# A change to a kernel

A Trainium2 kernel in raw Bass. Each change is traced through the code before it is run; then its result is given, and at the end why.

## The inputs

From the reference program:

~~~python
kernel_name = 'mk_adj_ffn_d1_adj_r2_b4e8ac'
~~~

The reference program's inputs, by name, type and shape:

~~~text
x: float32 [128, 64, 128]
adj: float32 [128, 64, 64]
L0_gnn_W_rel: float32 [128, 128]
L0_gnn_b_rel: float32 [128]
L0_gnn_W_root: float32 [128, 128]
L0_gnn_ln_gamma: float32 [128]
L0_gnn_ln_beta: float32 [128]
L0_ffn_Wg: float32 [8, 128]
L0_ffn_bg: float32 [8]
L0_ffn_W1: float32 [8, 512, 128]
L0_ffn_b1: float32 [8, 512]
L0_ffn_W2: float32 [8, 128, 512]
L0_ffn_b2: float32 [8, 128]
~~~

## The kernel

This version passes the check below. Parts that the changes do not touch are left out, as marked.

~~~python
import concourse.bass as bass
import concourse.mybir as mybir
from contextlib import ExitStack
F32 = mybir.dt.float32
F16 = mybir.dt.float16
I32 = mybir.dt.int32
ACT = mybir.ActivationFunctionType
ALU = mybir.AluOpType
AXX = mybir.AxisListType.X
P = 128
E = 8
HID = 512
C = HID // P
TILES = 64
GT = 4
GW = GT * P
NQ = TILES // GT
GS = (8, 16, 16, 16, 8)
G = len(GS)
T0 = [sum(GS[:g]) for g in range(G + 1)]
Q0 = [t // GT for t in T0]
NB = [s + E - 1 for s in GS]
P0 = [sum(NB[:g]) for g in range(G + 1)]
NP = P0[G]
TM, NBM = max(GS), max(NB)
BW = 2 * P
CW = 2 * BW
CH = [(g, p, min(2, P0[g + 1] - p)) for g in range(G) for p in range(P0[g], P0[g + 1], 2)]
C0 = [[c[0] for c in CH].index(g) for g in range(G)] + [len(CH)]
CB = [next(i for i, c in enumerate(CH) if c[1] <= p < c[1] + c[2]) for p in range(NP)]
XR, YR = 4, 3
EPS = 1e-5
XS = 4.0
W1S = 32.0
W2S = 64.0
HS = XS * W1S
YS = HS * W2S
NEG = -3.0e38
K_ID, K_ONE, K_M, K_E, K_BREL, K_BG, K_DESC, K_FIRST, K_GAM, K_BET, K_END = (
    0, 128, 256, 384, 512, 640, 648, 656, 656 + NBM, 657 + NBM, 658 + NBM)
H_ID, H_NEG, H_NEG2, H_TRI, H_ONE, H_B2M, H_END = 0, 128, 256, 384, 512, 640, 768
START = {6: 4, 7: 7, 8: 10, 9: 13, 10: 20, 11: 24, 12: 28, 13: 32, 14: 41, 15: 45}
STATS = {2: 1, 3: 15, 4: 37}
ROUTE = {2: 19, 3: 38, 4: 51}
COMBINE = {0: 30, 1: 32, 2: 66, 3: 68, 4: 70, 5: 72, 6: 90, 7: 92, 8: 94, 9: 96}
def turns(n, j, ring):
    return len(range(j, n, ring))
def group_of(n, starts):
    return max(g for g in range(G) if starts[g] <= n)
def build(nc, x, adj, wgn, w1, w2, b1, b2, kf, kh, out):
    ctx = ExitStack()
    with ctx:
        def sb(name, shape, dt=F32):
            return ctx.enter_context(nc.sbuf_tensor(name, shape, dt))
        def pb(name, dt=F32):
            return ctx.enter_context(nc.psum_tensor(name, [P, 512], dt))
        def sem(name):
            return ctx.enter_context(nc.semaphore(name))
        rows = [nc.dram_tensor(f"rows{b}", [BW * (NBM + 1), P], F32, kind="Internal").ap() for b in range(2)]
        yrows = [nc.dram_tensor(f"yrows{g}", [BW * NB[g], P], F32, kind="Internal").ap() for g in range(G)]
        KF = sb("KF", [P, K_END])
        KH = sb("KH", [P, H_END], F16)
        WGN = sb("WGN", [P, 2 * P + E])
        WF = sb("WF", [P, 2 * P + E])
        AF = sb("AF", [P, P])
        X = sb("X", [P, TILES * P])
        ADJ = sb("ADJ", [P, 4 * GW])
        YG = [sb("YG0", [P, 2 * TM * P]), sb("YG1", [P, 2 * TM * P])]
        W1H = sb("W1H", [P, E * HID], F16)
        W1L = sb("W1L", [P, E * HID], F16)
        W2H = sb("W2H", [P, E * HID], F16)
        W2L = sb("W2L", [P, E * HID], F16)
        B2 = sb("B2", [P, E * P], F16)
        N4 = sb("N4", [P, 4 * GW])
        T4 = sb("T4", [P, 4 * GW])
        U4 = sb("U4", [P, 4 * GW])
        SCI, SHI = sb("SCI", [P, 2 * TILES]), sb("SHI", [P, 2 * TILES])
        SC1 = sb("SC1", [P, TILES])
        SCO, SHO = sb("SCO", [P, TILES]), sb("SHO", [P, TILES])
        STI, STO = sb("STI", [P, TM * 6]), sb("STO", [P, 2 * GT * 6])
        MEANI, MDIFI, VARI = sb("MEANI", [P, TM]), sb("MDIFI", [P, TM]), sb("VARI", [P, TM])
        MEANO, MDIFO, VARO = sb("MEANO", [P, 2 * GT]), sb("MDIFO", [P, 2 * GT]), sb("VARO", [P, 2 * GT])
        RAI, RTI = sb("RAI", [P, 2 * TM]), sb("RTI", [P, 2 * TM])
        RAO, RTO = sb("RAO", [P, 2 * GT]), sb("RTO", [P, 2 * GT])
        XHL = sb("XHL", [P, 2 * TM * 2 * P], F16)
        LG = sb("LG", [P, TILES * E])
        LG2 = sb("LG2", [P, TM * E])
        M1, M2, KM = sb("M1", [P, TM]), sb("M2", [P, TM]), sb("KM", [P, TM])
        EQ = sb("EQ", [P, TM * E])
        OH = sb("OH", [P, 2 * TM * E])
        DM, EX, DEN = sb("DM", [P, TM]), sb("EX", [P, TM]), sb("DEN", [P, TM])
        PR = sb("PR", [P, 2 * TILES])
        MK = sb("MK", [P, E * TM], F16)
        TOT, SC, POS = sb("TOT", [P, E * TM]), sb("SC", [P, E * TM]), sb("POS", [P, E * TM])
        CNT = sb("CNT", [P, E])
        CNI, PADI = sb("CNI", [P, E], I32), sb("PADI", [P, E], I32)
        PADF, PEND, SHF = sb("PADF", [P, E]), sb("PEND", [P, E]), sb("SHF", [P, E])
        SLF = sb("SLF", [P, 2 * TM])
        IDX = sb("IDX", [P, 2 * TILES], I32)
        BEF = sb("BEF", [1, NBM * (E - 1)])
        BES = sb("BES", [1, NBM])
        BEI = sb("BEI", [1, NP], I32)
        IDLE = sb("IDLE", [P, 1])
        B1F, B1H, B1L = sb("B1F", [P, E * HID // P]), sb("B1H", [P, E * HID // P], F16), sb("B1L", [P, E * HID // P], F16)
        XT = sb("XT", [P, XR * 2 * CW], F16)
        YB = sb("YB", [P, YR * CW])
        HH = sb("HH", [P, 2 * C * BW], F16)
        HL = sb("HL", [P, 2 * C * BW], F16)
        B2F, BT = HL[:, :].bitcast(F32), HH[:, 0:E * P]
        ZW = 2 * (NBM + 1) * P // 4
        ZERO = XT[:, 0:2 * ZW].bitcast(F32)
        PH = [pb(f"PH{k}") for k in range(4)]
        PY = pb("PY")
        PA, PB, PC = pb("PA"), pb("PB"), pb("PC")
        WB = PA, PB, PH[0], PH[1], PH[2], PC, PY, PH[3]
        def banks(n):
            if n >= Q0[2]:
                return PA, PB, PC
            a, b = ((PA, PB), PH[0:2], (PY, PH[3]), (PH[2], PC), (PA, PB), PH[0:2])[n]
            return a, b, b
        kf_in, wgn_in, kh_in = sem("kf_in"), sem("wgn_in"), sem("kh_in")
        x_in = [sem(f"x_in{g}") for g in range(G)]
        adj_zero, adj_in = sem("adj_zero"), [sem(f"adj_in{k}") for k in range(4)]
        w1_in, w2_in, b1_in, b2_in = sem("w1_in"), sem("w2_in"), sem("b1_in"), sem("b2_in")
        zero_made, zero_out = sem("zero_made"), [sem("zero_out0"), sem("zero_out1")]
        fold_made, fold_done, wf_made = sem("fold_made"), sem("fold_done"), sem("wf_made")
        w_done, whi_made, w_rest, wlo_made = sem("w_done"), sem("whi_made"), sem("w_rest"), sem("wlo_made")
        b1hi_made, b1lo_made, b1_row = sem("b1hi_made"), sem("b1lo_made"), sem("b1_row")
        b2_zero, bt_made, b2_made = sem("b2_zero"), sem("bt_made"), sem("b2_made")
        dve_step, ones_made = sem("dve_step"), sem("ones_made")
        stats_made, sum_made = sem("stats_made"), sem("sum_made")
        h0_dve, h0_act, xn_dve, xn_act = sem("h0_dve"), sem("h0_act"), sem("xn_dve"), sem("xn_act")
        h0T_done, hT_made = sem("h0T_done"), sem("hT_made")
        u_done, u_made, conv_done, conv_read = sem("u_done"), sem("u_made"), sem("conv_done"), sem("conv_read")
        scale_made, xhi_made, xlo_made = sem("scale_made"), sem("xhi_made"), sem("xlo_made")
        xnT_done, xnT_made, score_done, score_made = sem("xnT_done"), sem("xnT_made"), sem("score_done"), sem("score_made")
        gap_made, ex_made, mask_made, rank_done = sem("gap_made"), sem("ex_made"), sem("mask_made"), sem("rank_done")
        rank_used, slots_made, experts_made = sem("rank_used"), sem("slots_made"), sem("experts_made")
        scattered = [sem(f"scattered{g}") for g in range(G)]
        xb_in = [sem(f"xb_in{j}") for j in range(XR)]
        ha_done, hb_done = sem("ha_done"), sem("hb_done")
        hia_made, hib_made, loa_made, lob_made = sem("hia_made"), sem("hib_made"), sem("loa_made"), sem("lob_made")
        y_done, y_made = sem("y_done"), sem("y_made")
        y_out = [sem(f"y_out{j}") for j in range(YR)]
        gathered = [sem(f"gathered{n}") for n in range(NQ)]
        combined, out_done = sem("combined"), sem("out_done")
        block = ctx.enter_context(nc.Block())
        def quad(t, n):
            return t[:, n % 4 * GW:(n % 4 + 1) * GW]
        def tile(t, k):
            return t[:, k * P:(k + 1) * P]
        def by_dve(n):
            return n < Q0[2] and n % 2 == 0
        def wait_normalized(engine, n, dve_sem, act_sem):
            if by_dve(n):
                engine.wait_ge(dve_sem, n // 2 + 1)
            else:
                engine.wait_ge(act_sem, n + 1 - len([k for k in range(n) if by_dve(k)]))
        def hi_lo(n):
            g = group_of(n, Q0)
            t = g % 2 * TM + (n - Q0[g]) * GT
            v = XHL[:, t * 2 * P:(t + GT) * 2 * P].rearrange("p (t s d) -> p s t d", s=2, d=P)
            return v[:, 0], v[:, 1]
        def chunk_rows(ch):
            g, p, n = CH[ch]
            return g, slice((p - P0[g]) * BW, (p - P0[g] + n) * BW), n * BW
        @block.sync
        def _(sp):
            def load_adj(n):
                d = quad(ADJ, n).rearrange("p (t c) -> p t c", c=P)
                s = adj[:, n * GT * 64:(n + 1) * GT * 64].rearrange("p (t c) -> p t c", c=64)
                sp.dma_start(d[0:64, :, 0:64], s[0:64]).then_inc(adj_in[n % 4], 16)
                sp.dma_start(d[64:P, :, 64:P], s[64:P]).then_inc(adj_in[n % 4], 16)
            def load_x(g):
                a, b = T0[g] * P, T0[g + 1] * P
                sp.dma_start(X[:, a:b], x[:, a:b]).then_inc(x_in[g], 16)
            def load_rows(ch):
                g, r, w = chunk_rows(ch)
                if ch == C0[g]:
                    sp.wait_ge(scattered[g], 2 * GS[g] * 16)
                if ch >= XR:
                    sp.wait_ge(hb_done, CH[ch - XR][1] + CH[ch - XR][2])
                o = XT[:, ch % XR * 2 * CW:ch % XR * 2 * CW + 2 * w].rearrange("p (s r) -> p s r", s=2)
                sp.dma_start_transpose(o, rows[g % 2][r, :].bitcast(F16)).then_inc(xb_in[ch % XR], 16)
            def store_out(n):
                sp.wait_ge(combined, n + 1)
                sp.dma_start(out[:, n * GW:(n + 1) * GW], X[:, n * GW:(n + 1) * GW]).then_inc(out_done, 16)
            def zero_rows(b):
                sp.wait_ge(zero_made, 1)
                sp.dma_start(rows[b].rearrange("(p n b) d -> p n (b d)", p=P, n=4),
                             ZERO.unsqueeze(1).to_broadcast([P, 4, ZW])).then_inc(zero_out[b], 16)
            load_x(0)
            sp.dma_start(KF[:, :], kf[:, :]).then_inc(kf_in, 16)
            sp.dma_start(WGN[:, :], wgn[:, :]).then_inc(wgn_in, 16)
            sp.wait_ge(adj_zero, 1)
            load_adj(0)
            load_adj(1)
            load_x(1)
            sp.dma_start(KH[:, :], kh[:, :]).then_inc(kh_in, 16)
            sp.dma_start(YG[0][:, :], w1[:, :]).then_inc(w1_in, 16)
            sp.dma_start(B1F[:, :], b1[:, :]).then_inc(b1_in, 16)
            load_adj(2)
            load_adj(3)
            sp.dma_start(YG[1][:, :], w2[:, :]).then_inc(w2_in, 16)
            for r in (0, 32):
                sp.dma_start(B2F[r:r + 1, :], b2[:, :]).then_inc(b2_in, 16)
# ... lines 207 to 211 left out
            sp.wait_ge(b1hi_made, 1)
            sp.dma_start(W1H[P - 1:P, :], B1H[:, :]).then_inc(b1_row, 16)
            sp.wait_ge(b1lo_made, 1)
            sp.dma_start(W1L[P - 1:P, :], B1L[:, :]).then_inc(b1_row, 16)
            for g in range(2, G):
                load_x(g)
            for b in range(2):
                sp.wait_ge(zero_out[b], 16)
            for ch in range(len(CH)):
                load_rows(ch)
                for n, at in START.items():
                    if ch == CB[at] + 2:
                        sp.wait_ge(conv_done, n - 3)
# ... lines 225 to 233 left out
        def _(pool):
# ... lines 235 to 237 left out
            def scatter(g):
                pool.wait_ge(slots_made, g + 1)
                pool.wait_ge(xlo_made, Q0[g + 1])
                pool.wait_ge(xhi_made, Q0[g + 1])
                pool.wait_ge(zero_out[g % 2], 16)
                if g >= 2:
# ... lines 244 to 252 left out
            def gather(g):
                for j in range(YR):
                    pool.wait_ge(y_out[j], 16 * turns(C0[g + 1], j, YR))
                if g >= 2:
                    pool.wait_ge(combined, Q0[g - 1])
                for t in range(GS[g]):
                    for k in range(2):
                        col = 2 * T0[g] + k * GS[g] + t
                        dst = (t * 2 + k) * P
                        nc.gpsimd.indirect_dma_start(
                            YG[g % 2][:, dst:dst + P], None, yrows[g],
                            bass.IndirectOffsetOnAxis(ap=IDX[:, col:col + 1], axis=0)).then_inc(gathered[Q0[g] + t // GT], 16)
            scatter(0)
            scatter(1)
# ... lines 267 to 277 left out
        def _(dve):
            steps = [0]
            def step(ins):
                ins.then_inc(dve_step, 1)
                steps[0] += 1
            def settle():
                dve.wait_ge(dve_step, steps[0])
            def once(ins):
                step(ins)
                settle()
            def guess(a, r, t):
                once(nc.vector.tensor_scalar(t.bitcast(I32), a.bitcast(I32), 1, None, ALU.logical_shift_right))
                once(nc.vector.tensor_scalar(r.bitcast(I32), t.bitcast(I32), -1.0, float(0x5F3759DF), ALU.mult, ALU.add))
            def newton(a, r, t):
                once(nc.vector.tensor_tensor(t, r, r, ALU.mult))
                once(nc.vector.scalar_tensor_tensor(t, t, -0.5, a, ALU.mult, ALU.mult))
                once(nc.vector.scalar_tensor_tensor(r, t, 1.5, r, ALU.add, ALU.mult))
            def moments(st, mean2, mdif, var):
                half = st.rearrange("p (k s) -> p s k", s=6)
                nc.vector.tensor_tensor(mean2, half[:, 1], half[:, 4], ALU.add)
                nc.vector.tensor_tensor(var, half[:, 2], half[:, 5], ALU.add)
                once(nc.vector.tensor_tensor(mdif, half[:, 1], half[:, 4], ALU.subtract))
                once(nc.vector.tensor_tensor(mdif, mdif, mdif, ALU.mult))
                once(nc.vector.scalar_tensor_tensor(var, mdif, P / 4.0, var, ALU.mult, ALU.add))
            def stats_in(g, i):
                if i == 0:
                    dve.wait_ge(x_in[g], 16)
                for k in range(GT * i, GT * i + GT):
                    step(nc.vector.bn_stats(STI[:, 6 * k:6 * k + 6], tile(X, T0[g] + k)))
            def scales_in_first(g):
                n = GS[g]
                settle()
                moments(STI[:, 0:6 * n], MEANI[:, 0:n], MDIFI[:, 0:n], VARI[:, 0:n])
                nc.vector.tensor_scalar(RAI[:, 0:n], VARI[:, 0:n], 1.0 / P, EPS, ALU.mult, ALU.add)
                once(nc.vector.tensor_scalar(RAI[:, n:2 * n], VARI[:, 0:n], (1.0 + EPS) / P, EPS * EPS, ALU.mult, ALU.add))
                a, r, t = RAI[:, 0:2 * n], SCI[:, 2 * T0[g]:2 * T0[g] + 2 * n], RTI[:, 0:2 * n]
                guess(a, r, t)
                newton(a, r, t)
            def scales_in_last(g):
                n, at = GS[g], 2 * T0[g]
                a, r, t = RAI[:, 0:2 * n], SCI[:, at:at + 2 * n], RTI[:, 0:2 * n]
                newton(a, r, t)
                newton(a, r, t)
                nc.vector.tensor_scalar(SC1[:, T0[g]:T0[g] + n], SCI[:, at:at + n], 1.0, None, ALU.add)
                for k in range(2):
                    ins = nc.vector.scalar_tensor_tensor(SHI[:, at + k * n:at + (k + 1) * n], MEANI[:, 0:n], -0.5,
                                                         SCI[:, at + k * n:at + (k + 1) * n], ALU.mult, ALU.mult)
                ins.then_inc(stats_made, 1)
                dve.wait_ge(stats_made, g + 1)
            def norm_in(n):
                g = group_of(n, Q0)
                if n >= 4:
                    dve.wait_ge(xnT_done, n - 3)
                    dve.wait_ge(xhi_made, n - 3)
                for k in range(GT):
                    t = n * GT + k
                    at = 2 * T0[g] + GS[g] + t - T0[g]
                    ins = nc.vector.tensor_scalar(quad(N4, n)[:, k * P:k * P + P - 1], X[:, t * P:t * P + P - 1],
                                                  SCI[:, at:at + 1], SHI[:, at:at + 1], ALU.mult, ALU.add)
                ins.then_inc(h0_dve, 1)
            def residual(n):
                dve.wait_ge(conv_done, n + 1)
                dve.wait_ge(sum_made, n + 1)
                xv = X[:, n * GW:(n + 1) * GW]
                nc.vector.scalar_tensor_tensor(xv, banks(n)[0][:, :], 0.0, xv, ALU.max, ALU.add).then_inc(conv_read, 1)
                dve.wait_ge(conv_read, n + 1)
            def stats_out(n, i):
                for k in range(GT):
                    at = 6 * (GT * i + k)
                    step(nc.vector.bn_stats(STO[:, at:at + 6], tile(X, n * GT + k)))
            def scales_out_first(n, m):
                k = GT * m
                settle()
                moments(STO[:, 0:6 * k], MEANO[:, 0:k], MDIFO[:, 0:k], VARO[:, 0:k])
                once(nc.vector.tensor_scalar(RAO[:, 0:k], VARO[:, 0:k], 1.0 / P, EPS, ALU.mult, ALU.add))
                a, r, t = RAO[:, 0:k], SCO[:, n * GT:n * GT + k], RTO[:, 0:k]
                guess(a, r, t)
                newton(a, r, t)
            def scales_out_last(n, m):
                k = GT * m
                a, r, t = RAO[:, 0:k], SCO[:, n * GT:n * GT + k], RTO[:, 0:k]
                newton(a, r, t)
                newton(a, r, t)
                nc.vector.scalar_tensor_tensor(SHO[:, n * GT:n * GT + k], MEANO[:, 0:k], -0.5, r,
                                               ALU.mult, ALU.mult).then_inc(scale_made, m)
            def norm_out(n):
                dve.wait_ge(scale_made, n + 1)
                for k in range(GT):
                    t = n * GT + k
                    ins = nc.vector.tensor_scalar(quad(N4, n)[:, k * P:k * P + P - 1], X[:, t * P:t * P + P - 1],
                                                  SCO[:, t:t + 1], SHO[:, t:t + 1], ALU.mult, ALU.add)
                ins.then_inc(xn_dve, 1)
            def split_low(n):
                dve.wait_ge(xhi_made, n + 1)
                hi, lo = hi_lo(n)
                nc.vector.scalar_tensor_tensor(lo, quad(N4, n).rearrange("p (t d) -> p t d", d=P), XS, hi,
                                               ALU.mult, ALU.subtract).then_inc(xlo_made, 1)
            def scores(n):
                dve.wait_ge(score_done, n + 1)
                src = banks(n)[0] if n < Q0[2] else PC
                nc.vector.tensor_copy(LG[:, n * GT * E:(n + 1) * GT * E], src[:, 0:GT * E]).then_inc(score_made, 1)
            def te(ap):
                return ap.rearrange("p (t e) -> p t e", e=E)
            def one_hot(m, src, top, oh):
                desc = KF[:, K_DESC:K_DESC + E].unsqueeze(1).to_broadcast([P, m, E])
                eq, km = te(EQ[:, 0:m * E]), KM[:, 0:m]
                once(nc.vector.tensor_reduce(top, te(src), AXX, ALU.max))
                once(nc.vector.tensor_tensor(eq, te(src), top.unsqueeze(2).to_broadcast([P, m, E]), ALU.is_equal))
                once(nc.vector.tensor_tensor(eq, eq, desc, ALU.mult))
                once(nc.vector.tensor_reduce(km, eq, AXX, ALU.max))
                once(nc.vector.tensor_tensor(te(oh), eq, km.unsqueeze(2).to_broadcast([P, m, E]), ALU.is_equal))
            def hots(m):
                return OH[:, 0:m * E], OH[:, TM * E:TM * E + m * E]
            def route_first(g):
                m = GS[g]
                dve.wait_ge(score_made, Q0[g + 1])
                one_hot(m, LG[:, T0[g] * E:T0[g + 1] * E], M1[:, 0:m], hots(m)[0])
            def route_second(g):
                m = GS[g]
                o1, o2 = hots(m)
                once(nc.vector.scalar_tensor_tensor(LG2[:, 0:m * E], o1, NEG, LG[:, T0[g] * E:T0[g + 1] * E], ALU.mult, ALU.add))
                one_hot(m, LG2[:, 0:m * E], M2[:, 0:m], o2)
                nc.vector.tensor_tensor(MK[:, 0:m * E].rearrange("p (e t) -> p t e", t=m), te(o1), te(o2),
                                        ALU.add).then_inc(mask_made, 1)
                nc.vector.tensor_tensor(DM[:, 0:m], M2[:, 0:m], M1[:, 0:m], ALU.subtract).then_inc(gap_made, 1)
            def route_slots(g):
                m = GS[g]
                tot, sc, pos = TOT[:, 0:m * E], SC[:, 0:m * E], POS[:, 0:m * E]
                def et(ap):
                    return ap.rearrange("p (e t) -> p e t", t=m)
                dve.wait_ge(rank_done, g + 1)
                once(nc.vector.tensor_copy(tot, PC[:, E * m:2 * E * m]))
                step(nc.vector.tensor_tensor_scan(sc, KF[:, K_ONE:K_ONE + E * m], tot, 0.0, ALU.mult, ALU.add))
                once(nc.vector.tensor_reduce(CNT[:, :], et(tot), AXX, ALU.add))
                step(nc.vector.tensor_tensor(pos, sc, tot, ALU.subtract))
                once(nc.vector.tensor_scalar(CNI[:, :], CNT[:, :], float(BW - 1), None, ALU.add))
                step(nc.vector.tensor_tensor(pos, pos, PC[:, 0:E * m], ALU.add))
                once(nc.vector.tensor_scalar(PADI[:, :], CNI[:, :], 8, 8, ALU.logical_shift_right, ALU.logical_shift_left))
                once(nc.vector.tensor_copy(PADF[:, :], PADI[:, :]))
                once(nc.vector.tensor_tensor_scan(PEND[:, :], KF[:, K_ONE:K_ONE + E], PADF[:, :], 0.0, ALU.mult, ALU.add))
                once(nc.vector.tensor_tensor(SHF[:, :], PEND[:, :], PADF[:, :], ALU.subtract))
                once(nc.vector.tensor_tensor(SHF[:, :], SHF[:, :], CNT[:, :], ALU.add))
                once(nc.vector.tensor_tensor(SHF[:, :], SHF[:, :], et(sc)[:, :, m - 1], ALU.subtract))
                nc.vector.tensor_tensor(et(pos), et(pos), SHF[:, :].unsqueeze(2).to_broadcast([P, E, m]), ALU.add).then_inc(rank_used, 1)
                dve.wait_ge(rank_used, g + 1)
            def route_rows(g):
                m = GS[g]
                pos = POS[:, 0:m * E].rearrange("p (e t) -> p t e", t=m)
                eq = te(EQ[:, 0:m * E])
                for k in range(2):
                    once(nc.vector.tensor_tensor(eq, te(hots(m)[k]), pos, ALU.mult))
                    once(nc.vector.tensor_reduce(SLF[:, k * m:(k + 1) * m], eq, AXX, ALU.add))
                nc.vector.tensor_copy(IDX[:, 2 * T0[g]:2 * T0[g + 1]], SLF[:, 0:2 * m]).then_inc(slots_made, 1)
            def route_blocks(g):
                m, b = GS[g], NB[g]
                bef = BEF[:, 0:b * (E - 1)].rearrange("p (b e) -> p b e", e=E - 1)
                once(nc.vector.tensor_tensor(bef, KF[0:1, K_FIRST:K_FIRST + b].unsqueeze(2).to_broadcast([1, b, E - 1]),
                                             PEND[0:1, 0:E - 1].unsqueeze(1).to_broadcast([1, b, E - 1]), ALU.is_ge))
                once(nc.vector.tensor_reduce(BES[:, 0:b], bef, AXX, ALU.add))
                nc.vector.tensor_scalar(BEI[:, P0[g]:P0[g + 1]], BES[:, 0:b], float(P), None, ALU.mult).then_inc(experts_made, 1)
                p1 = PR[:, 2 * T0[g]:2 * T0[g] + m]
                dve.wait_ge(ex_made, g + 1)
                once(nc.vector.tensor_scalar(DEN[:, 0:m], EX[:, 0:m], 1.0, None, ALU.add))
                once(nc.vector.reciprocal(p1, DEN[:, 0:m]))
                once(nc.vector.tensor_tensor(PR[:, 2 * T0[g] + m:2 * T0[g] + 2 * m], EX[:, 0:m], p1, ALU.mult))
            def low_half(p, h):
                dve.wait_ge((hia_made, hib_made)[h], p + 1)
                at = (p % 2 * 2 + h) * 2 * BW
                nc.vector.scalar_tensor_tensor(HL[:, at:at + 2 * BW], PH[p % 2 * 2 + h][:, :], 0.0, HH[:, at:at + 2 * BW],
                                               ALU.max, ALU.subtract).then_inc((loa_made, lob_made)[h], 1)
            def combine(n):
                g = group_of(n, Q0)
                dve.wait_ge(gathered[n], 2 * GT * 16)
                for e in range(2):
                    for k in range(GT):
                        t = n * GT + k
                        y = tile(YG[g % 2], (t - T0[g]) * 2 + e)
                        pr = 2 * T0[g] + e * GS[g] + t - T0[g]
                        ins = nc.vector.scalar_tensor_tensor(tile(X, t), y, PR[:, pr:pr + 1], tile(X, t), ALU.mult, ALU.add)
# ... lines 457 to 462 left out
            dve.wait_ge(kf_in, 16)
            once(nc.vector.tensor_scalar(AF[:, :], KF[:, K_M:K_M + P], KF[:, K_GAM:K_GAM + 1], None, ALU.mult))
            nc.vector.tensor_copy(AF[:, P - 1:P], KF[:, K_BET:K_BET + 1]).then_inc(fold_made, 1)
            dve.wait_ge(ones_made, 1)
            for i in range(2):
# ... lines 468 to 476 left out
            def pair_of_quads(n):
                for i in range(2):
                    residual(n + i)
                    stats_out(n + i, i)
                scales_out_first(n, 2)
                scales_out_last(n, 2)
                norm_out(n)
            pair_of_quads(0)
            split_low(0)
            split_low(1)
            scores(0)
            scores(1)
            route_first(0)
            route_second(0)
            norm_in(4)
            route_slots(0)
            route_rows(0)
            route_blocks(0)
            dve.wait_ge(b1hi_made, 1)
            nc.vector.scalar_tensor_tensor(B1L[:, :], B1F[:, :], W1S, B1H[:, :], ALU.mult, ALU.subtract).then_inc(b1lo_made, 1)
            dve.wait_ge(bt_made, 1)
            nc.vector.scalar_tensor_tensor(B2[32:33, :], B2F[32:33, :], YS / 64.0, BT[32:33, :],
                                           ALU.mult, ALU.subtract).then_inc(b2_made, 1)
            pair_of_quads(2)
            split_low(2)
            split_low(3)
            scores(2)
            scores(3)
            pair_of_quads(4)
            split_low(4)
            split_low(5)
            scores(4)
            scores(5)
            route_first(1)
            route_second(1)
            for p in range(NP):
                for n, at in START.items():
                    if p == at + 5:
                        split_low(n)
                        scores(n)
                    if p == at + 2:
                        residual(n)
                    if p == at + 3:
                        scales_out_first(n, 1)
                    if p == at + 4:
                        scales_out_last(n, 1)
                low_half(p, 0)
                low_half(p, 1)
                for n, at in START.items():
                    if p == at + 2:
                        stats_out(n, 0)
                for g, at in STATS.items():
                    for i in range(GS[g] // GT):
                        if p == at + i // 2:
                            stats_in(g, i)
                    if p == at + 2:
                        scales_in_first(g)
                        scales_in_last(g)
                if p == 0:
                    route_slots(1)
                    route_rows(1)
                if p == 1:
                    route_blocks(1)
                for g, at in ROUTE.items():
                    if p == at:
                        route_first(g)
                    if p == at + 1:
                        route_second(g)
                    if p == at + 2:
                        route_slots(g)
                        route_rows(g)
                    if p == at + 3:
                        route_blocks(g)
                for n, at in COMBINE.items():
                    if p == at:
                        combine(n)
            for n in range(NQ):
                if n not in COMBINE:
                    combine(n)
        @block.scalar
        def _(act):
            def h0_make(n):
                g = group_of(n, Q0)
                act.wait_ge(stats_made, g + 1)
                act.wait_ge(ones_made, 1)
                if n >= 4:
                    act.wait_ge(xnT_done, n - 3)
                    act.wait_ge(xlo_made, n - 3)
                for k in range(GT):
                    t = n * GT + k
                    at = 2 * T0[g] + GS[g] + t - T0[g]
                    ins = nc.scalar.activation(quad(N4, n)[:, k * P:k * P + P - 1], X[:, t * P:t * P + P - 1], ACT.Identity,
                                               bias=SHI[:, at:at + 1], scale=SCI[:, at:at + 1])
                ins.then_inc(h0_act, 1)
            def plus_norm(n):
                g = group_of(n, Q0)
                act.wait_ge(stats_made, g + 1)
                wait_normalized(act, n, h0_dve, h0_act)
                for k in range(GT):
                    t = n * GT + k
                    at = 2 * T0[g] + t - T0[g]
                    ins = nc.scalar.activation(tile(X, t), tile(X, t), ACT.Identity, bias=SHI[:, at:at + 1], scale=SC1[:, t:t + 1])
                ins.then_inc(sum_made, 1)
            def norm_out(n):
                act.wait_ge(scale_made, n + 1)
                for k in range(GT):
                    t = n * GT + k
                    ins = nc.scalar.activation(quad(N4, n)[:, k * P:k * P + P - 1], X[:, t * P:t * P + P - 1], ACT.Identity,
                                               bias=SHO[:, t:t + 1], scale=SCO[:, t:t + 1])
                ins.then_inc(xn_act, 1)
            def hT_copy(n):
                act.wait_ge(h0T_done, n + 1)
                if n >= 4:
                    act.wait_ge(score_done, n - 3)
                nc.scalar.copy(quad(T4, n), banks(n)[0][:, :]).then_inc(hT_made, 1)
            def u_copy(n):
                act.wait_ge(u_done, n + 1)
                nc.scalar.copy(quad(U4, n), banks(n)[1][:, :]).then_inc(u_made, 1)
            def split_high(n):
                wait_normalized(act, n, xn_dve, xn_act)
                g = group_of(n, Q0)
                if g >= 2:
                    act.wait_ge(scattered[g - 2], 2 * GS[g - 2] * 16)
                nc.scalar.activation(hi_lo(n)[0], quad(N4, n).rearrange("p (t d) -> p t d", d=P), ACT.Copy,
                                     scale=XS).then_inc(xhi_made, 1)
            def xnT_copy(n):
                act.wait_ge(xnT_done, n + 1)
                nc.scalar.copy(quad(T4, n), banks(n)[2][:, :]).then_inc(xnT_made, 1)
            def exp_gap(g):
                act.wait_ge(gap_made, g + 1)
                nc.scalar.activation(EX[:, 0:GS[g]], DM[:, 0:GS[g]], ACT.Exp).then_inc(ex_made, 1)
            def weight_high(c):
                act.wait_ge(w_done, c + 1)
                if c < E:
                    nc.scalar.mul(W1H[0:P - 1, c * HID:(c + 1) * HID], WB[c // E * 4 + c % 4][0:P - 1, :], W1S).then_inc(whi_made, 1)
                else:
                    nc.scalar.mul(W2H[:, (c - E) * HID:(c - E + 1) * HID], WB[c // E * 4 + c % 4][:, :], W2S).then_inc(whi_made, 1)
            def weight_low(c):
                act.wait_ge(w_rest, c + 1)
                if c < E:
                    nc.scalar.mul(W1L[0:P - 1, c * HID:(c + 1) * HID], WB[c // E * 4 + c % 4][0:P - 1, :], W1S).then_inc(wlo_made, 1)
                else:
                    nc.scalar.mul(W2L[:, (c - E) * HID:(c - E + 1) * HID], WB[c // E * 4 + c % 4][:, :], W2S).then_inc(wlo_made, 1)
            def four_high(a):
                for c in range(a, a + 4):
                    weight_high(c)
            def four_low(a):
                for c in range(a, a + 4):
                    weight_low(c)
            def high_half(p, h):
                act.wait_ge((ha_done, hb_done)[h], p + 1)
                if p >= 2:
                    act.wait_ge(y_done, p - 1)
                at = (p % 2 * 2 + h) * 2 * BW
                nc.scalar.activation(HH[:, at:at + 2 * BW], PH[p % 2 * 2 + h][:, :], ACT.Relu).then_inc((hia_made, hib_made)[h], 1)
            def y_copy(p):
                ch = CB[p]
                act.wait_ge(y_done, p + 1)
                if p == CH[ch][1] and ch >= YR:
                    act.wait_ge(y_out[ch % YR], 16 * (ch // YR))
                at = ch % YR * CW + (p - CH[ch][1]) * BW
                nc.scalar.mul(YB[:, at:at + BW], PY[:, 0:BW], 1.0 / YS).then_inc(y_made, 1)
            def store_y(ch):
                g, r, w = chunk_rows(ch)
                act.wait_ge(y_made, CH[ch][1] + CH[ch][2])
                act.dma_start(yrows[g][r, :].rearrange("(k p) d -> p k d", p=P),
                              YB[:, ch % YR * CW:ch % YR * CW + w].rearrange("p (k d) -> p k d", d=P)).then_inc(y_out[ch % YR], 16)
            act.wait_ge(b2_zero, 1)
            nc.scalar.activation(IDLE[:, :], B2[:, 0:1], ACT.Identity)
            act.wait_ge(fold_done, 1)
            nc.scalar.copy(WF[:, :], PA[:, 0:2 * P + E]).then_inc(wf_made, 1)
            h0_make(1)
            for n in (0, 1):
                hT_copy(n)
            for n in (0, 1):
                u_copy(n)
            plus_norm(0)
# ... lines 654 to 672 left out
            act.wait_ge(b1_in, 16)
            nc.scalar.mul(B1H[:, :], B1F[:, :], W1S).then_inc(b1hi_made, 1)
            act.wait_ge(b2_in, 32)
            nc.scalar.activation(B2[0:1, :], B2F[0:1, :], ACT.Copy, scale=YS / 64.0).then_inc(b2_made, 1)
# ... lines 677 to 699 left out
            for p in range(NP):
                high_half(p, 0)
                high_half(p, 1)
                for ch, (g, first, n) in enumerate(CH):
                    if p == first + n + 1:
                        store_y(ch)
                for n, at in START.items():
                    if p == at + 5:
                        xnT_copy(n)
                    if p == at + 1:
                        u_copy(n)
                if p:
                    y_copy(p - 1)
                for n, at in START.items():
                    if p == at - 1:
                        h0_make(n)
                for n, at in START.items():
                    if p == at + 5:
                        split_high(n)
# ... lines 719 to 722 left out
                    if p == at:
                        hT_copy(n)
                for g, at in ROUTE.items():
                    if p == at + 2:
                        exp_gap(g)
            y_copy(NP - 1)
            for ch, (g, first, n) in enumerate(CH):
                if first + n + 1 >= NP:
                    store_y(ch)
        @block.tensor
        def _(pe):
            ident, ident16 = KF[:, K_ID:K_ID + P], KH[:, H_ID:H_ID + P]
            def h0_transpose(n):
                wait_normalized(pe, n, h0_dve, h0_act)
                for k in range(GT):
                    last = nc.tensor.transpose(tile(banks(n)[0], k), tile(quad(N4, n), k), ident)
                last.then_inc(h0T_done, 1)
            def relation(n):
                pe.wait_ge(hT_made, n + 1)
                for k in range(GT):
                    last = nc.tensor.matmul(tile(banks(n)[1], k), tile(quad(T4, n), k), WF[:, 0:P], start=True, stop=True)
                last.then_inc(u_done, 1)
            def convolve(n):
                pe.wait_ge(u_made, n + 1)
                pe.wait_ge(adj_in[n % 4], 32 * (n // 4 + 1))
                for k in range(GT):
                    o = tile(banks(n)[0], k)
                    nc.tensor.matmul(o, tile(quad(T4, n), k), WF[:, P:2 * P], start=True, stop=False)
                    last = nc.tensor.matmul(o, tile(quad(ADJ, n), k), tile(quad(U4, n), k), start=False, stop=True)
                last.then_inc(conv_done, 1)
            def xn_transpose(n):
                wait_normalized(pe, n, xn_dve, xn_act)
                for k in range(GT):
                    last = nc.tensor.transpose(tile(banks(n)[2], k), tile(quad(N4, n), k), ident)
                last.then_inc(xnT_done, 1)
            def score(n):
                pe.wait_ge(xnT_made, n + 1)
                bank = banks(n)[0] if n < Q0[2] else PC
                if n < Q0[2]:
                    pe.wait_ge(conv_read, n + 1)
                for k in range(GT):
                    last = nc.tensor.matmul(bank[:, k * E:(k + 1) * E], tile(quad(T4, n), k), WF[:, 2 * P:2 * P + E], start=True, stop=True)
                last.then_inc(score_done, 1)
            def rank(g):
                m = GS[g] * E
                pe.wait_ge(mask_made, g + 1)
                nc.tensor.matmul(PC[:, 0:m], KH[:, H_TRI:H_TRI + P], MK[:, 0:m], start=True, stop=True)
                nc.tensor.matmul(PC[:, m:2 * m], KH[:, H_ONE:H_ONE + P], MK[:, 0:m], start=True, stop=True).then_inc(rank_done, 1)
            def weight_whole(c):
                if c >= 4:
                    pe.wait_ge(wlo_made, c - 3)
                if c < E:
                    nc.tensor.matmul(WB[c // E * 4 + c % 4][0:P - 1, :], KF[:, K_M:K_M + P - 1], YG[0][:, c * HID:(c + 1) * HID],
                                     start=True, stop=True).then_inc(w_done, 1)
                else:
                    nc.tensor.matmul(WB[c // E * 4 + c % 4][:, :], ident, YG[1][:, (c - E) * HID:(c - E + 1) * HID],
                                     start=True, stop=True).then_inc(w_done, 1)
            def weight_rest(c):
                pe.wait_ge(whi_made, c + 1)
                if c < E:
                    nc.tensor.matmul(WB[c // E * 4 + c % 4][0:P - 1, :], KH[0:P - 1, H_NEG:H_NEG + P - 1], W1H[0:P - 1, c * HID:(c + 1) * HID],
                                     start=False, stop=True, skip_group_check=True).then_inc(w_rest, 1)
                else:
                    nc.tensor.matmul(WB[c // E * 4 + c % 4][:, :], KH[:, H_NEG2:H_NEG2 + P], W2H[:, (c - E) * HID:(c - E + 1) * HID],
                                     start=False, stop=True, skip_group_check=True).then_inc(w_rest, 1)
            def four_whole(a):
                for c in range(a, a + 4):
                    weight_whole(c)
            def four_rest(a):
                for c in range(a, a + 4):
                    weight_rest(c)
            def expert(p):
                return nc.values_load(BEI[0:1, p:p + 1], engines=(mybir.EngineType.PE,), min_val=0, max_val=(E - 1) * P,
                                      skip_runtime_bounds_check_because="the count of ends at or under a block is at most seven")
            def hidden(p, e):
                ch = CB[p]
                at = ch % XR * 2 * CW + (p - CH[ch][1]) * BW
                hi, lo = XT[:, at:at + BW], XT[:, at + CH[ch][2] * BW:at + (CH[ch][2] + 1) * BW]
                if p == CH[ch][1]:
                    pe.wait_ge(xb_in[ch % XR], 16 * (ch // XR + 1))
                for h in range(2):
                    if p >= 2:
                        pe.wait_ge((loa_made, lob_made)[h], p - 1)
                    for c in (2 * h, 2 * h + 1):
                        o = PH[p % 2 * 2 + h][:, c % 2 * BW:(c % 2 + 1) * BW]
                        wh = W1H[:, bass.ds(e * C + c * P, P)]
                        wl = W1L[:, bass.ds(e * C + c * P, P)]
                        nc.tensor.matmul(o, wh, hi, start=True, stop=False)
                        nc.tensor.matmul(o, wh, lo, start=False, stop=False)
                        last = nc.tensor.matmul(o, wl, hi, start=False, stop=True)
                    last.then_inc((ha_done, hb_done)[h], 1)
            def output(p, e):
                pe.wait_ge(loa_made, p + 1)
                pe.wait_ge(lob_made, p + 1)
                if p:
                    pe.wait_ge(y_made, p)
                py = PY
                nc.tensor.matmul(py[:, 0:BW], KH[:, H_B2M:H_B2M + P], B2[:, bass.ds(e, P)].unsqueeze(1).to_broadcast([P, 2, P]),
                                 start=True, stop=False, skip_group_check=True)
                for c in range(C):
                    wh = W2H[:, bass.ds(e * C + c * P, P)]
                    wl = W2L[:, bass.ds(e * C + c * P, P)]
                    for t in range(2):
                        at = (p % 2 * C + c) * BW + t * P
                        o = py[:, t * P:(t + 1) * P]
                        nc.tensor.matmul(o, HH[:, at:at + P], wh, start=False, stop=False, skip_group_check=True)
                        nc.tensor.matmul(o, HL[:, at:at + P], wh, start=False, stop=False, skip_group_check=True)
                    for t in range(2):
                        at = (p % 2 * C + c) * BW + t * P
                        o = py[:, t * P:(t + 1) * P]
                        last = nc.tensor.matmul(o, HH[:, at:at + P], wl, start=False, stop=c == C - 1, skip_group_check=True)
                last.then_inc(y_done, 1)
            pe.wait_ge(kf_in, 16)
            pe.wait_ge(wgn_in, 16)
            pe.wait_ge(fold_made, 1)
            nc.tensor.matmul(PA[:, 0:P], AF[:, :], WGN[:, 0:P], start=True, stop=True)
            nc.tensor.matmul(PA[:, P:2 * P], AF[:, :], WGN[:, P:2 * P], start=True, stop=False)
            nc.tensor.matmul(PA[:, P:2 * P], KF[0:1, K_E:K_E + P], KF[0:1, K_BREL:K_BREL + P], start=False, stop=True)
            nc.tensor.matmul(PA[:, 2 * P:2 * P + E], KF[:, K_M:K_M + P], WGN[:, 2 * P:2 * P + E], start=True, stop=False)
            nc.tensor.matmul(PA[:, 2 * P:2 * P + E], KF[0:1, K_E:K_E + P], KF[0:1, K_BG:K_BG + E], start=False, stop=True).then_inc(fold_done, 1)
            pe.wait_ge(wf_made, 1)
            def first_half(a, b):
                for n in (a, b):
                    h0_transpose(n)
                for n in (a, b):
                    relation(n)
                for n in (a, b):
                    convolve(n)
            first_half(0, 1)
            first_half(2, 3)
            for n in (0, 1):
                xn_transpose(n)
            for n in (0, 1):
                score(n)
            pe.wait_ge(kh_in, 16)
            pe.wait_ge(w1_in, 16)
            pe.wait_ge(score_made, 2)
            four_whole(0)
            rank(0)
            four_rest(0)
            four_whole(4)
            four_rest(4)
            pe.wait_ge(wlo_made, 8)
            first_half(4, 5)
            for n in (2, 3):
                if n == 3:
                    pe.wait_ge(rank_used, 1)
                xn_transpose(n)
            for n in (2, 3):
                score(n)
            pe.wait_ge(w2_in, 16)
            pe.wait_ge(score_made, 4)
            four_whole(8)
            four_rest(8)
            for n in (4, 5):
                xn_transpose(n)
            for n in (4, 5):
                score(n)
            four_whole(12)
            four_rest(12)
            pe.wait_ge(wlo_made, 16)
            pe.wait_ge(b1_row, 32)
            pe.wait_ge(b2_made, 2)
            pe.wait_ge(score_made, Q0[2])
            before = None
            for p in range(NP):
                if p in P0:
                    pe.wait_ge(experts_made, P0.index(p) + 1)
                for g, at in ROUTE.items():
                    if p == at + 2:
                        pe.wait_ge(score_made, Q0[g + 1])
                        rank(g)
                e = expert(p)
                hidden(p, e)
                if p == 0:
                    rank(1)
                for n, at in START.items():
                    if p == at + 5:
                        pe.wait_ge(score_made, n)
                        pe.wait_ge(rank_used, group_of(n, Q0))
                        xn_transpose(n)
                    if p == at + 1:
                        pe.wait_ge(u_made, n)
                        relation(n)
                if p:
                    output(p - 1, before)
                before = e
                for n, at in START.items():
                    if p == at + 5:
                        score(n)
                    if p == at + 1:
                        convolve(n)
                    if p == at:
                        pe.wait_ge(conv_read, n)
                        pe.wait_ge(score_made, min(n, Q0[2]))
                        h0_transpose(n)
            output(NP - 1, before)
def kernel(**inputs):
    import numpy as np
    import concourse.bacc as bacc
    from concourse.bass_utils import run_bass_kernel_spmd
    def c(a):
        return np.ascontiguousarray(a)
    a = {k: np.asarray(v) for k, v in inputs.items()}
    f32, f16 = np.float32, np.float16
    k = np.arange(P)
    m = np.eye(P, dtype=f32)
    m[P - 1] = -1
    m[:, P - 1] = 0
    e127 = np.zeros((P, P), f32)
    e127[:, P - 1] = 1
    kf = c(np.concatenate([
        np.eye(P, dtype=f32), np.ones((P, P), f32), m, e127,
        np.broadcast_to(a["L0_gnn_b_rel"], (P, P)),
        np.broadcast_to(a["L0_ffn_bg"], (P, E)),
        np.broadcast_to(np.arange(E, 0, -1, dtype=f32), (P, E)),
        np.broadcast_to(np.arange(NBM, dtype=f32) * BW, (P, NBM)),
        a["L0_gnn_ln_gamma"][:, None], a["L0_gnn_ln_beta"][:, None]], axis=1))
    kf[:, K_M:K_M + P] = m
    b2m = np.zeros((P, P), f16)
    b2m[0] = b2m[32] = 64
    kh = c(np.concatenate([np.eye(P, dtype=f16), -np.eye(P, dtype=f16) / f16(W1S), -np.eye(P, dtype=f16) / f16(W2S), (k[:, None] < k[None, :]).astype(f16), np.ones((P, P), f16),
                           b2m], axis=1))
    arrays = {
        "x": c(a["x"].reshape(TILES, P, P).transpose(1, 0, 2).reshape(P, TILES * P)),
        "adj": c(a["adj"].reshape(TILES, 2, 64, 64).transpose(1, 3, 0, 2).reshape(P, TILES * 64)),
        "wgn": c(np.concatenate([a["L0_gnn_W_rel"], a["L0_gnn_W_root"], a["L0_ffn_Wg"].T], axis=1)),
        "w1": c(a["L0_ffn_W1"].transpose(2, 0, 1).reshape(P, E * HID)),
        "w2": c(a["L0_ffn_W2"].reshape(E, P, C, P).transpose(3, 0, 2, 1).reshape(P, E * HID)),
        "b1": c(a["L0_ffn_b1"].reshape(P, E * HID // P)),
        "b2": c(a["L0_ffn_b2"].reshape(1, E * P)),
        "kf": kf, "kh": kh,
    }
    nc = bacc.Bacc("TRN2", target_bir_lowering=False, num_devices=1)
    aps = {n: nc.dram_tensor("in_" + n, v.shape, mybir.dt.from_np(v.dtype), kind="ExternalInput").ap()
           for n, v in arrays.items()}
    out = nc.dram_tensor("out", (P, TILES * P), F32, kind="ExternalOutput").ap()
# ... lines 960 to 964 left out
~~~

## The check

Each version is built for the chip and then run in the instruction-level simulator with its race detector on. The run must end, and the outputs must be finite and agree with the reference within bounds. A version can fail by a data race, a semaphore race, a deadlock, NaN or inf, wrong values, a read of memory that it has not written, or a refusal by the build. The simulator fills memory that was never written with NaN and refuses most reads of bytes that still belong to an earlier tile.

## Change 1, to the kernel above

~~~diff
--- before.py
+++ after.py
@@ -39,9 +39,9 @@
 K_ID, K_ONE, K_M, K_E, K_BREL, K_BG, K_DESC, K_FIRST, K_GAM, K_BET, K_END = (
     0, 128, 256, 384, 512, 640, 648, 656, 656 + NBM, 657 + NBM, 658 + NBM)
 H_ID, H_NEG, H_NEG2, H_TRI, H_ONE, H_B2M, H_END = 0, 128, 256, 384, 512, 640, 768
-START = {6: 4, 7: 7, 8: 10, 9: 13, 10: 20, 11: 24, 12: 28, 13: 32, 14: 41, 15: 45}
-STATS = {2: 1, 3: 15, 4: 37}
-ROUTE = {2: 19, 3: 38, 4: 51}
+START = {6: 5, 7: 7, 8: 9, 9: 11, 10: 17, 11: 20, 12: 23, 13: 26, 14: 39, 15: 43}
+STATS = {2: 1, 3: 12, 4: 35}
+ROUTE = {2: 16, 3: 32, 4: 49}
 COMBINE = {0: 30, 1: 32, 2: 66, 3: 68, 4: 70, 5: 72, 6: 90, 7: 92, 8: 94, 9: 96}
 def turns(n, j, ring):
     return len(range(j, n, ring))
@@ -112,7 +112,7 @@
         PH = [pb(f"PH{k}") for k in range(4)]
         PY = pb("PY")
         PA, PB, PC = pb("PA"), pb("PB"), pb("PC")
-        WB = PA, PB, PH[0], PH[1], PH[2], PC, PY, PH[3]
+        WB = 2 * [PA, PB, PH[0], PH[1]] + [PH[2], PC, PY, PH[3]] + [PH[2], PA, PY, PH[3]]
         def banks(n):
             if n >= Q0[2]:
                 return PA, PB, PC
@@ -511,9 +511,6 @@
             route_second(1)
             for p in range(NP):
                 for n, at in START.items():
-                    if p == at + 5:
-                        split_low(n)
-                        scores(n)
                     if p == at + 2:
                         residual(n)
                     if p == at + 3:
@@ -525,6 +522,9 @@
                 for n, at in START.items():
                     if p == at + 2:
                         stats_out(n, 0)
+                    if p == at + 5:
+                        split_low(n)
+                        scores(n)
                 for g, at in STATS.items():
                     for i in range(GS[g] // GT):
                         if p == at + i // 2:
@@ -535,7 +535,7 @@
                 if p == 0:
                     route_slots(1)
                     route_rows(1)
-                if p == 1:
+                if p == 5:
                     route_blocks(1)
                 for g, at in ROUTE.items():
                     if p == at:
@@ -608,15 +608,15 @@
             def weight_high(c):
                 act.wait_ge(w_done, c + 1)
                 if c < E:
-                    nc.scalar.mul(W1H[0:P - 1, c * HID:(c + 1) * HID], WB[c // E * 4 + c % 4][0:P - 1, :], W1S).then_inc(whi_made, 1)
+                    nc.scalar.mul(W1H[0:P - 1, c * HID:(c + 1) * HID], WB[c][0:P - 1, :], W1S).then_inc(whi_made, 1)
                 else:
-                    nc.scalar.mul(W2H[:, (c - E) * HID:(c - E + 1) * HID], WB[c // E * 4 + c % 4][:, :], W2S).then_inc(whi_made, 1)
+                    nc.scalar.mul(W2H[:, (c - E) * HID:(c - E + 1) * HID], WB[c][:, :], W2S).then_inc(whi_made, 1)
             def weight_low(c):
                 act.wait_ge(w_rest, c + 1)
                 if c < E:
-                    nc.scalar.mul(W1L[0:P - 1, c * HID:(c + 1) * HID], WB[c // E * 4 + c % 4][0:P - 1, :], W1S).then_inc(wlo_made, 1)
+                    nc.scalar.mul(W1L[0:P - 1, c * HID:(c + 1) * HID], WB[c][0:P - 1, :], W1S).then_inc(wlo_made, 1)
                 else:
-                    nc.scalar.mul(W2L[:, (c - E) * HID:(c - E + 1) * HID], WB[c // E * 4 + c % 4][:, :], W2S).then_inc(wlo_made, 1)
+                    nc.scalar.mul(W2L[:, (c - E) * HID:(c - E + 1) * HID], WB[c][:, :], W2S).then_inc(wlo_made, 1)
             def four_high(a):
                 for c in range(a, a + 4):
                     weight_high(c)
@@ -772,18 +772,18 @@
                 if c >= 4:
                     pe.wait_ge(wlo_made, c - 3)
                 if c < E:
-                    nc.tensor.matmul(WB[c // E * 4 + c % 4][0:P - 1, :], KF[:, K_M:K_M + P - 1], YG[0][:, c * HID:(c + 1) * HID],
+                    nc.tensor.matmul(WB[c][0:P - 1, :], KF[:, K_M:K_M + P - 1], YG[0][:, c * HID:(c + 1) * HID],
                                      start=True, stop=True).then_inc(w_done, 1)
                 else:
-                    nc.tensor.matmul(WB[c // E * 4 + c % 4][:, :], ident, YG[1][:, (c - E) * HID:(c - E + 1) * HID],
+                    nc.tensor.matmul(WB[c][:, :], ident, YG[1][:, (c - E) * HID:(c - E + 1) * HID],
                                      start=True, stop=True).then_inc(w_done, 1)
             def weight_rest(c):
                 pe.wait_ge(whi_made, c + 1)
                 if c < E:
-                    nc.tensor.matmul(WB[c // E * 4 + c % 4][0:P - 1, :], KH[0:P - 1, H_NEG:H_NEG + P - 1], W1H[0:P - 1, c * HID:(c + 1) * HID],
+                    nc.tensor.matmul(WB[c][0:P - 1, :], KH[0:P - 1, H_NEG:H_NEG + P - 1], W1H[0:P - 1, c * HID:(c + 1) * HID],
                                      start=False, stop=True, skip_group_check=True).then_inc(w_rest, 1)
                 else:
-                    nc.tensor.matmul(WB[c // E * 4 + c % 4][:, :], KH[:, H_NEG2:H_NEG2 + P], W2H[:, (c - E) * HID:(c - E + 1) * HID],
+                    nc.tensor.matmul(WB[c][:, :], KH[:, H_NEG2:H_NEG2 + P], W2H[:, (c - E) * HID:(c - E + 1) * HID],
                                      start=False, stop=True, skip_group_check=True).then_inc(w_rest, 1)
             def four_whole(a):
                 for c in range(a, a + 4):
@@ -878,9 +878,10 @@
                 xn_transpose(n)
             for n in (4, 5):
                 score(n)
+            pe.wait_ge(score_made, Q0[2] - 1)
             four_whole(12)
+            rank(1)
             four_rest(12)
-            pe.wait_ge(wlo_made, 16)
             pe.wait_ge(b1_row, 32)
             pe.wait_ge(b2_made, 2)
             pe.wait_ge(score_made, Q0[2])
@@ -888,14 +889,12 @@
             for p in range(NP):
                 if p in P0:
                     pe.wait_ge(experts_made, P0.index(p) + 1)
+                e = expert(p)
+                hidden(p, e)
                 for g, at in ROUTE.items():
                     if p == at + 2:
                         pe.wait_ge(score_made, Q0[g + 1])
                         rank(g)
-                e = expert(p)
-                hidden(p, e)
-                if p == 0:
-                    rank(1)
                 for n, at in START.items():
                     if p == at + 5:
                         pe.wait_ge(score_made, n)
@@ -904,6 +903,8 @@
                     if p == at + 1:
                         pe.wait_ge(u_made, n)
                         relation(n)
+                if p == 1:
+                    pe.wait_ge(wlo_made, 16)
                 if p:
                     output(p - 1, before)
                 before = e
~~~

### Trace

1. Hunks in order.
- START, STATS, ROUTE: new step numbers for quads 6 and 8 to 15 and groups 2 to 4; semaphores unchanged.
- WB: 16 entries; c=13 moves from PC to PA, the rest as before.
- DVE loop: `split_low(n)`, `scores(n)` move behind `low_half` of step at+5.
- `route_blocks(1)` moves from p=1 to p=5 (BEI, EX, PR, PEND, experts_made, ex_made).
- `weight_high/low/whole/rest`: index `WB[c]`.
- PE prologue: `score_made >= 5` before `four_whole(12)`; `rank(1)` (PC) between `four_whole(12)` and `four_rest(12)`; `wlo_made >= 16` removed there.
- PE loop: `rank(g)` moves behind `hidden(p)`; `wlo_made >= 16` added at p=1 before `output(0)`.

2. Constants. Q0 = [0,2,6,10,14,16], NB = [15,23,23,23,15], P0 = [0,15,38,61,84,99]. banks(4) = (PA, PB, PB), banks(5) = (PH0, PH1, PH1). New WB[8..11] = PH2, PC, PY, PH3; WB[12..15] = PH2, PA, PY, PH3.

3. Is PA free for `weight_whole(13)`? `score(4)` writes `banks(4)[0]` = PA; `scores(4)` on DVE reads it and raises score_made to 5. The new `pe.wait_ge(score_made, Q0[2] - 1)` is a wait for 5 and closes this. `residual(4)` read PA earlier on DVE, and `score(4)` waits `conv_read >= 5`. PA is next written by `h0_transpose(6)` at p=5, after `wlo_made >= 16` at p=1.

4. Is PC free for the early `rank(1)`? Its previous user is c=9: `weight_low(9)` reads it and raises wlo_made to 10. `weight_whole(15)` waits `wlo_made >= c - 3` = 12, and `rank(1)` follows on PE. `rank(1)` waits `mask_made >= 2`, from `route_second(1)`, which needs score_made 6, which needs `score(5)`, already issued. No cycle on these lines. PC is then read by `route_slots(1)` at DVE p=0 (rank_used 2) and next written by `xn_transpose(6)` at p=10, which waits `rank_used >= group_of(6)` = 2. Ordered.

5. The removed `wlo_made >= 16`. It ordered all ScalarE reads of WB[12..15] before the loop's PSUM writes. Now it stands at p=1 after `hidden(1, e)`.
- p=0: `hidden(0)` writes `PH[0]`, `PH[1]`. These belong to banks(5) and c=2,3,6,7. `score_made >= 6` covers `scores(5)` on PH0; `score(5)` waited `xnT_made >= 6` for PH1. W1L is covered by `wlo_made >= 8`. No open access.
- p=1: `hidden(1)` writes `PH[p % 2 * 2 + h]` = PH2 (h=0) and PH3 (h=1) with `start=True`. WB[12] = PH2 and WB[15] = PH3. `weight_low(12)` and `weight_low(15)` read them on ScalarE after `w_rest >= 13` and `w_rest >= 16`, raising wlo_made to 13 and 16.

6. Does any PE wait between `four_rest(12)` and `hidden(1)` imply wlo_made 13 or 16? The waits in order:
- `whi_made >= 13..16` in `weight_rest`: from `weight_high`, which reads the bank before the rest matmul; `weight_low(c)` can only start after `weight_rest(c)` finishes, so these do not cover `weight_low(15)`.
- `b1_row >= 32`: from b1hi_made and b1lo_made, early in the ACT and DVE prologues.
- `b2_made >= 2`: the DVE increment waits bt_made, placed in DVE before `pair_of_quads(2)`; the printed ACT increment is `B2[0:1, :]`, before lines 677 to 699. DVE must pass `bt_made` before `scores(2..4)`, which PE needs before `four_whole(12)`, so bt_made cannot follow `weight_low(12)`.
- `score_made >= 6`, `experts_made >= 1`: both issued on DVE before the loop and independent of w_rest 13.
- `xb_in[0] >= 16` at p=0: load of chunk 0, behind `scattered[0]`, group 0 only. Chunk 0 holds p=0 and 1, so `hidden(1)` has `p != CH[ch][1]` and no xb wait.
- `(loa_made, lob_made)` waits are under `if p >= 2`; p=1 skips them. At p=0 `output` is skipped by `if p:`, and no START or ROUTE hook fires at p=0 or 1 (smallest START is 5).
The position of `four_low(12)` in ACT lies in left-out lines; the only counter it raises is wlo_made, whose last PE wait before `hidden(1)` is 12. In the old code the removed line covered this. The Trainium skill, "PSUM — Partial Sum Buffer", states that a TensorE write and a ScalarE read on one bank and quadrant collide, and that such accesses must be guarded by semaphore per bank. `hidden(1)` overwrites PH2 and PH3 with nothing ordering it after `weight_low(12)` and `weight_low(15)`: a write-after-read race on every schedule. The new wait at p=1 comes after `hidden(1, e)` and protects PY (c=14) and W2L for `output(0)`.

7. Could a deadlock come first? The race is met at PE p=1, so only the prologue and p=0 matter. PE `rank(1)` now blocks `four_rest(12)` until `mask_made >= 2`. DVE needs `split_low(4), (5)` (xhi_made 6) and `scores(5)` before that. If ACT issued `four_low(12)` before `split_high(5)` or `xnT_copy(5)` there would be a cycle; `xnT_copy(4,5)` must precede `four_high(12)` because PE's `score(5)` precedes `four_whole(12)`. `split_high(5)` is in left-out lines and is not decided here. ACT `exp_gap(1)` waits gap_made 2, also from `route_second(1)`, which does not need PE's `four_rest(12)`.

8. Later schedule, briefly.
- `route_blocks(1)` at p=5 raises experts_made to 2, needed by PE at p=15. PEND stays until `route_slots(2)` at p=18. EX is rewritten by `exp_gap(2)` after gap_made 3 (DVE p=17), later than p=5.
- ROUTE[2]=16: quad 9 has START 11, `scores(9)` at p=16 stands before `route_first(2)` in the same trip; score_made reaches 10. ROUTE[3]=32 follows quad 13 (26+5=31); ROUTE[4]=49 follows quad 15 (48).
- `rank(2)` at PE p=18 waits score_made 10 and mask_made 3 (DVE p=17); `route_slots(2)` at DVE p=18 follows `low_half(18)`, and `hidden(18)` now precedes `rank(2)`. No cycle.
- START spacing of 2 for quads 6 to 9: `h0_transpose(7)` at p=7 waits `conv_read >= 7` from `residual(6)` at DVE p=7, which precedes `low_half(7)`; `convolve(6)` was at p=6. Consistent.
- STATS[3]=12: scales at p=14, `h0_make(10)` at p=16. STATS[2]: scales at p=3, `h0_make(6)` at p=4.

9. Weighing. The unordered pair of steps 5 and 6, `hidden(1)` writing PH2 and PH3 against `weight_low(12)` and `weight_low(15)` reading them, lacks an ordering wait on every schedule and is met at the second loop trip. A prologue cycle through left-out ACT lines is only possible, and later schedule faults would come after. The version is expected to fail with a PSUM data race.

Verdict before the run: it fails with a data race (chance of passing: 5 in 100).

### Result

The version failed with a data race.

~~~text
PsumBankConflict: PSUM bank conflict (core 0): PE WRITE(PH2) and the earlier Activation READ(PH2) both use PSUM bank 2, partitions 0-31, and nothing orders them: the earlier instruction is Activation instruction #107 and engine PE is only synchronized with Activation instructions through #106.
Prior Instruction I-3128 : ACT Activation wait:S[w_rest]>=13 out=[dt.float16@W2L_set+2048:[[4096, 128], [1, 512]]] in=[dt.float32@PH2_set:[[512, 128], [1, 512]], 0, 64, 0] func=ActivationFunctionType.Identity  update:S[wlo_made]++1
Current Instruction I-4707 :  PE Matmult out=[dt.float32@PH2_set:[[512, 128], [1, 256]]] in=[dt.float16@XT_set+256:[[4096, 128], [1, 256]], dt.float16@W1H_set:R[PE_tmp_4705][[4096, 128], [1, 128]]] start_tensor_calc=True stop_tensor_calc=False tile_size=(128, 128) tile_position=(0, 0) 
~~~

## Trying a fix

Step 6 found it: the current instruction is `hidden(1)` writing PH2; Activation instruction #107, with `w_rest>=13` and W2L offset 2048, is `weight_low(12)`. PE is synchronized only through #106. `wlo_made >= 16` must precede `hidden(1)`, covering PH3 too; `hidden(0)` need not wait.

~~~diff
--- before.py
+++ after.py
@@ -890,4 +890,6 @@
                 if p in P0:
                     pe.wait_ge(experts_made, P0.index(p) + 1)
+                if p == 1:
+                    pe.wait_ge(wlo_made, 16)
                 e = expert(p)
                 hidden(p, e)
@@ -904,6 +906,4 @@
                         pe.wait_ge(u_made, n)
                         relation(n)
-                if p == 1:
-                    pe.wait_ge(wlo_made, 16)
                 if p:
                     output(p - 1, before)
~~~

The wait now orders the reads of PH2 and PH3 before `hidden(1)`, and still covers PY and W2L before `output(0)`. No new cycle is expected: the old kernel needed a count of 16 before `hidden(0)`, so the left-out `four_low(12)` likely precedes ScalarE's loop. The run already reached `weight_low(12)`, past the prologue cycle feared in step 7. The remaining risk is the denser START and ROUTE schedule against left-out ScalarE, SP and Pool lines. Chance of passing: 84 in 100.

The patched version passed the check.

The run confirms that the moved wait closes the pair, and that the rest of the change passes the check with it; it does not test any hunk alone, and the patched version was not run on a chip. This is a cure. It gives up the overlap of `expert(1)` and `hidden(1)` with the last `weight_low` reads; `hidden(0)` keeps its overlap. The place of `four_low(12)` lies in left-out lines, but the kernel before the change fixes it ahead of ScalarE's loop: there the PE waited for a count of 16 before `hidden(0)`, and `high_half(0, 0)`, the first call of that loop, waits for `hidden(0)`.

## Why change 1 failed

A wait that alone orders the reads of a bank before the next write to it must stand before that write. Steps 5 and 6 derive this from the bank indices. Before the change, the wait for all sixteen `weight_low` reads stood ahead of the whole PE loop, so no trip could overwrite a weight bank early. On a chip, a late read would also put hidden-layer values into W2L (not run).

The trace in hindsight. Steps 5 and 6 decided it, and they hold. Step 6 left the place of `four_low(12)` open and step 7 that of `split_high(5)`, as both lie in left-out ScalarE lines. The first run settles that no other PE wait covered `weight_low(12)`, and that the prologue gets past `rank(1)`. The patched version keeps the same prologue and schedule, so its pass also settles the later checks of step 8 for the simulator. The PH3 pair with `weight_low(15)` was not reported; the same moved wait covers it.

To carry over. When a wait is moved from before a loop into it, list every PSUM bank and SBUF buffer it released, and see that this wait or another ordering stands before the first loop instruction that needs each of them. Run trips 0 and 1 by hand, because ring waits under `if p >= 2` are skipped there.
